# Sobel edge embedding, top-27 token attention, quantised feed-forward block over sixteen images

A Trainium2 kernel in raw Bass, and a series of changes to it. Each change is traced through the code, then its result is given.

Sixteen three-channel images are handled in four groups of four, each image spread over 32 partitions with eight rows per partition. SP loads the images, passes the norms and slots through DRAM to change their layout, and stores `out9`. The vector engine does the gradient, normalisation, top-k and quantisation arithmetic, ScalarE the roots, exponentials and several PSUM copies, and TensorE the matmuls and transposes into eight PSUM banks. Each of these engines runs its own loop over the groups. Named semaphores with cumulative targets in `g` order the engines, and `Chain` makes the vector engine wait after each instruction passed to it.

## The inputs

The reference program's inputs, by name, type and shape:

~~~text
x: float32 [16, 3, 256, 256]
cls_tok: float32 [1, 1, 256]
L0_attn_in_proj_w: float32 [768, 256]
L0_attn_in_proj_b: float32 [768]
L0_attn_out_w: float32 [256, 256]
L0_attn_out_b: float32 [256]
L0_ffn_w1: float32 [1024, 256]
L0_ffn_conv_w: float32 [1024, 1, 3]
L0_ffn_conv_b: float32 [1024]
L0_ffn_w2: float32 [256, 1024]
~~~

## The kernel

This version passes the check below. Parts that the changes do not touch are left out, as marked.

~~~python
from contextlib import ExitStack
import concourse.bass as bass
from concourse import mybir
ALU = mybir.AluOpType
ACT = mybir.ActivationFunctionType
AX = mybir.AxisListType.X
F32 = mybir.dt.float32
F16 = mybir.dt.float16
BF16 = mybir.dt.bfloat16
I32 = mybir.dt.int32
P = 128
B, CH, H, W = 16, 3, 256, 256
D = 256
S = H + 1
TOPK = 27
GB = 4
GROUPS = B // GB
BLK = P // GB
ROWS = H // BLK
ROW9 = ROWS + 1
HALF = ROWS // 2
PADW = W + 2
SLOTS = 32
HEADS, HD = 16, 16
HEADS_HALF = HEADS // 2
FF = 1024
FT = FF // P
DT = D // P
HI_MASK = -4096
QGRID = 1.5 * 2.0 ** 11
RGRID = 1.5 * 2.0 ** 12
ROUND = 1.5 * 2.0 ** 23
TINY = 1e-36
EPS = 1e-5
C_IDENT, C_IOTA, C_MEAN, C_MEANC, C_ONES = 0, 128, 256, 384, 512
C_MASKH = 640
C_COL = C_MASKH + HEADS_HALF
K_NRGRID, K_TINY, K_ROWBASE, K_KEEP, K_FIRST = range(5)
C_WIDTH = C_COL + 5
def constants():
    import numpy as np
    c = np.zeros((P, C_WIDTH), np.float32)
    p = np.arange(P)
    q = np.arange(P)
    c[:, C_IDENT:C_IDENT + P] = np.eye(P)
    c[:, C_IOTA:C_IOTA + P] = q[None]
    same = (p[:, None] // BLK == q[None] // SLOTS) & (q[None] % SLOTS == SLOTS - 1)
    c[:, C_MEAN:C_MEAN + P] = same
    c[:, C_MEANC:C_MEANC + P] = same & (p[:, None] % BLK == 0)
    c[:, C_ONES:C_ONES + P] = 1.0
    c[:, C_MASKH:C_MASKH + HEADS_HALF] = p[:, None] // HD == np.arange(HEADS_HALF)[None]
    c[:, C_COL + K_NRGRID] = -RGRID
    c[:, C_COL + K_TINY] = TINY
    c[:, C_COL + K_ROWBASE] = SLOTS * p + SLOTS - 1
    c[:, C_COL + K_KEEP] = p % SLOTS != SLOTS - 1
    c[:, C_COL + K_FIRST] = p % BLK == 0
    return c
class Chain:
    def __init__(self, eng, sem, base=0):
        self.eng, self.sem, self.base, self.n = eng, sem, base, 0
    def __call__(self, ins):
        self.n += 1
        ins.then_inc(self.sem, 1)
        self.eng.wait_ge(self.sem, self.base + self.n)
def tower_kernel(nc, x, cls_tok, w_in, b_qk, b_v, w_out, b_out, w1, conv_w, conv_b, w2, const, out):
    U_STEPS = 59
    G_STEPS = 199
    IMG_IN = 16 * 3 * GB * CH
    OUT_DONE = 16 * (GB + 1)
    A_STEPS = 4
    with ExitStack() as ctx:
        def sb(name, shape, dt=F32):
            return ctx.enter_context(nc.sbuf_tensor(name, shape, dt))
        def sem(name):
            return ctx.enter_context(nc.semaphore(name))
        banks = [ctx.enter_context(nc.psum_tensor(f"bank{i}", [P, 512], F32)) for i in range(8)]
        cst = sb("cst", [P, C_WIDTH])
        ident = cst[:, C_IDENT:C_IDENT + P]
        iota = cst[:, C_IOTA:C_IOTA + P]
        ones = cst[:, C_ONES:C_ONES + P]
        mask_h = cst[:, C_MASKH:C_MASKH + HEADS_HALF]
        def col(k, n=P):
            return cst[0:n, C_COL + k:C_COL + k + 1]
        identb = sb("identb", [P, P], BF16)
        img = sb("img", [P, CH, ROWS + 2, PADW])
        h9 = sb("h9", [P, ROW9, D])
        y9 = sb("y9", [P, ROW9, D])
        out9 = sb("out9", [P, ROW9, D])
        win = sb("win", [P, DT, 3 * D])
        wout = sb("wout", [P, DT, D])
        w1q = sb("w1q", [P, DT, FF], BF16)
        w2q = sb("w2q", [P, FT, D], BF16)
        bin_col = sb("bin_col", [P, 4])
        bv_row = sb("bv_row", [P, D])
        bo_row = sb("bo_row", [P, D])
        cw = sb("cw", [P, FT, 3])
        cb = sb("cb", [P, FT])
        alpha = sb("alpha", [P, 2])
        e9 = sb("e9", [P, ROW9])
        small = sb("small", [P, 16, ROW9])
# ... lines 101 to 110 left out
        ARENA = [0]
        def take(words):
            a = arena[:, ARENA[0]:ARENA[0] + words]
            ARENA[0] += words
            assert ARENA[0] <= 18 * 1024, ARENA
            return a
        HW = HALF * W
# ... lines 118 to 127 left out
        V = take(2 * D).rearrange("p (t n) -> p t n", t=2)
# ... lines 129 to 150 left out
        e_dram = nc.dram_tensor("e_dram", [P, ROWS], F32).ap()
        s_dram = nc.dram_tensor("s_dram", [P, ROWS], F32).ap()
        c_dram = nc.dram_tensor("c_dram", [P, 1], F32).ap()
        ec_dram = nc.dram_tensor("ec_dram", [1, 1], F32).ap()
        const_in = sem("const_in")
        w1_in, w2_in = sem("w1_in"), sem("w2_in")
        img_in = sem("img_in")
        img_used = sem("img_used")
        pads_zero = sem("pads_zero")
# ... lines 160 to 201 left out
        fq_ready = sem("fq_ready"); o_psum = sem("o_psum"); o_taken = sem("o_taken")
        out_ready = sem("out_ready"); out_done = sem("out_done")
        A0, A1, B0, B1, C0, C1, T0, T1 = banks
        def row_cols(t, j):
            if j == ROWS:
                return t[:, :, 0:1].to_broadcast([P, GB, BLK])
            return t[:, :, 1 + j:1 + j + ROWS * (BLK - 1) + 1:ROWS]
        block = ctx.enter_context(nc.Block())
        @block.sync
        def _(sp):
            def load_images(g, c):
                for b in range(GB):
                    body = x[bass.ds((g * GB + b) * CH + c, 1), :, :].rearrange("o (p r) w -> (o p) r w", r=ROWS)
                    lo = b * BLK
                    sp.dma_start(img[lo:lo + BLK, c, 1:ROWS + 1, 1:W + 1], body).then_inc(img_in, 16)
                    sp.dma_start(img[lo + 1:lo + BLK, c, 0, 1:W + 1],
                                 body[0:BLK - 1, ROWS - 1, :]).then_inc(img_in, 16)
                    sp.dma_start(img[lo:lo + BLK - 1, c, ROWS + 1, 1:W + 1],
                                 body[1:BLK, 0, :]).then_inc(img_in, 16)
            sp.dma_start(cst[:, :], const).then_inc(const_in, 16)
            sp.dma_start(h9[:, ROWS, :], cls_tok[0:1, :].to_broadcast([P, D])).then_inc(const_in, 16)
            sp.wait_ge(pads_zero, 1)
            for c in range(CH):
                load_images(0, c)
            sp.dma_start(stage.rearrange("p (t n) -> p t n", t=DT),
                         w1.rearrange("(t p) n -> p t n", p=P)).then_inc(w1_in, 16)
            sp.dma_start(stage2.rearrange("p (t n) -> p t n", t=FT),
                         w2.rearrange("(t p) n -> p t n", p=P)).then_inc(w2_in, 16)
            sp.dma_start(win[:, :, :], w_in.rearrange("(t p) n -> p t n", p=P)).then_inc(const_in, 16)
            sp.dma_start(wout[:, :, :], w_out.rearrange("(t p) n -> p t n", p=P)).then_inc(const_in, 16)
            sp.dma_start(bin_col[:, :], b_qk).then_inc(const_in, 16)
            sp.dma_start(bv_row[:, :], b_v[0:1, :].to_broadcast([P, D])).then_inc(const_in, 16)
            sp.dma_start(bo_row[:, :], b_out[0:1, :].to_broadcast([P, D])).then_inc(const_in, 16)
            sp.dma_start(cw[:, :, :], conv_w).then_inc(const_in, 16)
            sp.dma_start(cb[:, :], conv_b).then_inc(const_in, 16)
            sp.wait_ge(e_ready, 1)
            sp.dma_start(ec_dram, e9[0:1, ROWS:ROW9]).then_inc(e_out, 16)
            sp.wait_ge(e_out, 16)
            sp.dma_start(topk[:, 0, 0:1], ec_dram.to_broadcast([GB, 1])).then_inc(erow_in, 16)
            def group(g, first=False, last=False):
                if not last:
                    for c in range(CH):
                        sp.wait_ge(img_used, g * CH + c + 1)
                        load_images(g + 1, c)
                sp.wait_ge(e_ready, g + 2)
                sp.dma_start(e_dram, e9[:, 0:ROWS]).then_inc(e_out, 16)
                sp.wait_ge(e_out, g * 16 + 32)
                sp.dma_start(topk[:, 0, 1:S], e_dram.rearrange("(b r) j -> b (r j)", b=GB)).then_inc(erow_in, 16)
                sp.wait_ge(slots_ready, g + 1)
                sp.dma_start(s_dram.rearrange("(b r) j -> b (r j)", b=GB), topk[:, 5, 1:S]).then_inc(slots_out, 16)
                if not first:
                    sp.wait_ge(out_done, g * OUT_DONE)
                sp.dma_start(c_dram.rearrange("(b r) o -> b (r o)", b=GB), clsslot[:, :]).then_inc(slots_out, 16)
                sp.wait_ge(slots_out, g * 32 + 32)
                sp.dma_start(slot9[:, 0:ROWS], s_dram).then_inc(slot9_in, 16)
                sp.dma_start(slot9[:, ROWS:ROW9], c_dram).then_inc(slot9_in, 16)
                sp.wait_ge(out_ready, g + 1)
                for b in range(GB):
                    sp.dma_start(out[bass.ds(g * GB + b, 1), 1:S, :].rearrange("o (p r) d -> (o p) r d", r=ROWS),
                                 out9[b * BLK:(b + 1) * BLK, 0:ROWS, :]).then_inc(out_done, 16)
                sp.dma_start(out[bass.ds(g * GB, GB), 0, :], out9[0:P:BLK, ROWS, :]).then_inc(out_done, 16)
            group(0, first=True)
            with sp.Fori(1, GROUPS - 1) as g:
                group(g)
            group(GROUPS - 1, last=True)
            sp.wait_ge(out_done, GROUPS * OUT_DONE)
        @block.gpsimd
        def _(pool):
            nc.gpsimd.memset(img[:, :, :, :], 0.0).then_inc(pads_zero, 1)
        @block.vector
        def _(dve):
            v = nc.vector
            def settle():
                v.memset(small[:, 14, 0:1], 0.0)
            def bc(a, n):
                return a.unsqueeze(2).to_broadcast([a.shape[0], a.shape[1], n])
            def hi(out_, in_):
                return v.tensor_scalar(out_.bitcast(I32), in_.bitcast(I32), HI_MASK, None, ALU.bitwise_and)
            def tt(o, a, b, op):
                return v.tensor_tensor(o, a, b, op)
            def stt(o, a, s, b, op0, op1):
                return v.scalar_tensor_tensor(out=o, in0=a, scalar=s, in1=b, op0=op0, op1=op1)
            def ordered_sum(step, rows, src, width, o):
                a, b2, c2, d2 = (red[:, k, 0:rows, :] for k in range(4))
                if width == 16:
                    step(v.tensor_reduce(a[:, :, 0:16], src.rearrange("p r (k l) -> p r l k", l=16), AX, ALU.add))
                    f = a.rearrange("p r (m s l) -> p r m s l", m=2, s=2)
                    for m in range(2):
                        step(tt(b2[:, :, 4 * m:4 * m + 4], f[:, :, m, 0, :], f[:, :, m, 1, :], ALU.add))
                    step(tt(c2[:, :, 0:4], b2[:, :, 0:4], b2[:, :, 4:8], ALU.add))
                else:
                    step(v.tensor_reduce(a[:, :, 0:8], src.rearrange("p r (w k) -> p r w k", k=32), AX, ALU.add))
                    step(tt(c2[:, :, 0:4], a[:, :, 0:4], a[:, :, 4:8], ALU.add))
                step(tt(d2[:, :, 0:2], c2[:, :, 0:4:2], c2[:, :, 1:4:2], ALU.add))
                step(tt(o.unsqueeze(2), d2[:, :, 0:1], d2[:, :, 1:2], ALU.add))
            def exact_root(step, val, o, n_root):
                rows = val.shape[1]
# ... lines 299 to 329 left out
                step(tt(q, d, bc(rsd, D), ALU.mult))
                step(hi(qh, q))
                step(tt(ql, q, qh, ALU.subtract))
                step(tt(t, qh, bc(sdh, D), ALU.mult))
                step(tt(d, d, t, ALU.subtract))
                step(tt(t, qh, bc(sdl, D), ALU.mult))
                step(tt(d, d, t, ALU.subtract))
                step(tt(t, ql, bc(sdh, D), ALU.mult))
                step(tt(d, d, t, ALU.subtract))
                step(tt(t, ql, bc(sdl, D), ALU.mult))
                step(tt(d, d, t, ALU.subtract))
                step(tt(d, d, bc(rsd, D), ALU.mult))
                step(tt(yy, q, d, ALU.add))
                step(tt(t, yy, yy, ALU.mult))
                ordered_sum(step, rows, t, 8, ssq)
                v.tensor_scalar(ssq, ssq, 1.0, None, ALU.mult).then_inc(root_in, 1)
                dve.wait_ge(root_in, n_root + 1)
                exact_root(step, ssq, e9[:, lo:hi_], n_root + 1)
                v.tensor_scalar(e9[:, lo:hi_], e9[:, lo:hi_], 1.0, None, ALU.mult).then_inc(e_ready, 1)
            step = Chain(dve, vstep0)
            dve.wait_ge(const_in, 16 * 9)
            step(v.tensor_copy(identb[:, :], ident))
            step(v.tensor_scalar(bo_row[:, :], bo_row[:, :], col(K_KEEP), None, ALU.mult))
            ones_row = topk[:, 7, :]
            step(v.memset(ones_row, 1.0))
            for k, (raw, width, dst) in enumerate(((stage, FF, w1q), (stage2, D, w2q))):
                dve.wait_ge((w1_in, w2_in)[k], 16)
                v.tensor_reduce(alpha[:, k:k + 1], raw, AX, ALU.add, apply_absolute_value=True).then_inc(wabs, 1)
            for k, (raw, dst) in enumerate(((stage, w1q), (stage2, w2q))):
                a = alpha[:, k:k + 1]
                dve.wait_ge(wsum, k + 1)
                step(v.tensor_scalar(a, (C0, C1)[k][:, 0:1], 1.0 / (FF * D), 1e-5, ALU.mult, ALU.max))
                step(v.reciprocal(small[:, 0, 0:1], a))
                step(v.tensor_scalar(raw, raw, small[:, 0, 0:1], ROUND, ALU.mult, ALU.add))
                step(v.tensor_scalar(raw, raw, ROUND, -1.0, ALU.subtract, ALU.max))
                step(v.tensor_scalar(dst.rearrange("p t n -> p (t n)"), raw, 1.0, None, ALU.min))
            step(v.tensor_scalar(alpha[:, :], alpha[:, :], 1.0 / 127.0, None, ALU.mult))
            exact_norm(step, ROWS, ROW9, 1)
            def gradients(c):
                def px(r, n, w):
                    return img[:, bass.ds(c, 1), r:r + n, w:w + W].rearrange("p o r w -> p (o r) w")
                ustep(stt(edge, px(0, ROWS + 2, 1), 2.0, px(0, ROWS + 2, 0), ALU.mult, ALU.add))
                for f in range(2):
                    r = HALF * f
                    gx, gy, t = tmp[f][0:3]
                    ustep(tt(gy, px(r, HALF, 2), edge[:, r + 2:r + 2 + HALF, :], ALU.subtract))
                    ustep(tt(gy, edge[:, r:r + HALF, :], gy, ALU.add))
                    ustep(tt(gy, gy, px(r + 2, HALF, 2), ALU.subtract))
                    ustep(stt(gx, px(r + 1, HALF, 2), 2.0, px(r, HALF, 0), ALU.mult, ALU.subtract))
                    ustep(stt(t, px(r + 1, HALF, 0), -2.0, px(r, HALF, 2), ALU.mult, ALU.add))
                    ustep(tt(t, t, px(r + 2, HALF, 0), ALU.subtract))
                    ustep(tt(gx, gx, t, ALU.add))
                    tt(gx, gx, px(r + 2, HALF, 2), ALU.add).then_inc(grads, 1)
                dve.wait_ge(grads, n2 + 2)
            def hypot(c):
                for f in range(2):
                    a, b, mx, mn, mh, ml, t = tmp[f]
                    dve.wait_ge(mags, n2 + f + 1)
                    ustep(tt(mx, a, b, ALU.max))
                    tt(mn, a, b, ALU.min).then_inc(extremes, 1)
                    dve.wait_ge(extremes, n2 + f + 1)
                    ustep(hi(mh, mx))
                    ustep(tt(ml, mx, mh, ALU.subtract))
# ... lines 393 to 413 left out
                    dve.wait_ge(resid, n2 + f + 1)
                    ustep(stt(t, u, -RGRID, a, ALU.add, ALU.mult))
                for f in range(2):
                    a, b, mx, u, hsq, lsq, t = tmp[f]
                    dve.wait_ge(residsq, n2 + f + 1)
                    ustep(stt(t, t, -2.0, lsq, ALU.mult, ALU.add))
                    stt(b, hsq, 1.0, t, ALU.add, ALU.add).then_inc(arg, 1)
                    dve.wait_ge(arg, n2 + f + 1)
                for f in range(2):
                    rsq, b, mx, y0, x1, s1, xp = tmp[f]
                    sh = sh16[:, f, :, :]
                    dve.wait_ge(roots, n2 + f + 1)
                    ustep(tt(rsq, b, rsq, ALU.subtract))
                    ustep(tt(x1, rsq, y0, ALU.mult))
                    ustep(tt(s1, sh, x1, ALU.add))
                    tt(xp, s1, sh, ALU.subtract).then_inc(rstep, 1)
                    dve.wait_ge(rstep, n2 + f + 1)
                    ustep(stt(x1, sh, 2.0, xp, ALU.mult, ALU.mult))
                    ustep(tt(rsq, rsq, x1, ALU.subtract))
                for f in range(2):
                    rsq, xsq, mx, y0, x1, s1, xp = tmp[f]
                    dve.wait_ge(rstepsq, n2 + f + 1)
                    ustep(tt(rsq, rsq, xsq, ALU.subtract))
                    ustep(tt(rsq, rsq, y0, ALU.mult))
                    ustep(tt(rsq, s1, rsq, ALU.add))
                    ustep(tt(rsq, mx, rsq, ALU.mult))
                    hh = h9[:, f * HALF:(f + 1) * HALF, :]
                    ustep(tt(hh, hh, rsq, ALU.add))
            with dve.Fori(0, GROUPS) as g:
                step = Chain(dve, vstep, g * G_STEPS)
                step(v.memset(h9[:, 0:ROWS, :], 0.0))
                dve.wait_ge(img_in, g * IMG_IN + IMG_IN)
                settle()
                with dve.Fori(0, CH) as c:
                    n = g * CH + c
                    n2 = n * 2
                    ustep = Chain(dve, vstep_u, n * U_STEPS)
                    gradients(c)
                    v.memset(small[:, 15, 0:1], 0.0).then_inc(img_used, 1)
                    dve.wait_ge(img_used, n + 1)
                    hypot(c)
                    settle()
                    assert ustep.n == U_STEPS, ustep.n
                dve.wait_ge(root_in, g * 2 + 2)
                exact_norm(step, 0, ROWS, g * 2 + 3)
                dve.wait_ge(e_ready, g + 2)
                er, ew, gt, eq, cum, slot, tk = (topk[:, k, :] for k in range(7))
                dve.wait_ge(erow_in, g * 16 + 32)
                src = er
                for k in range(4):
                    settle()
                    step(v.max(best[:, k, :], src))
                    if k < 3:
                        settle()
                        step(v.match_replace(ew, best[:, k, :], src, -1.0))
                        src = ew
                kth = best[:, 3, TOPK - 25:TOPK - 24]
                step(v.tensor_scalar(gt, er, kth, None, ALU.is_gt))
                step(v.tensor_reduce(cnt[:, 0:1], gt, AX, ALU.add))
                step(v.tensor_scalar(cnt[:, 0:1], cnt[:, 0:1], -1.0, float(TOPK), ALU.mult, ALU.add))
                step(v.tensor_scalar(eq, er, kth, None, ALU.is_equal))
                step(v.tensor_tensor_scan(cum, ones_row, eq, 0.0, ALU.mult, ALU.add))
                step(stt(tk, cum, cnt[:, 0:1], eq, ALU.is_le, ALU.mult))
                step(tt(tk, tk, gt, ALU.add))
                step(v.tensor_tensor_scan(cum, ones_row, tk, 0.0, ALU.mult, ALU.add))
                step(stt(slot, cum, -float(SLOTS), tk, ALU.add, ALU.mult))
                step(v.tensor_scalar(slot, slot, col(K_ROWBASE, GB), None, ALU.add))
                v.tensor_copy(clsslot[:, :], slot[:, 0:1].to_broadcast([GB, BLK])).then_inc(slots_ready, 1)
                dve.wait_ge(slot9_in, g * 32 + 32)
# ... lines 483 to 486 left out
                for b in range(GB):
# ... lines 488 to 492 left out
                    dve.wait_ge(q_taken, g * 2 + 2)
                    for t in range(DT):
                        ins = tt(qbd[:, t, :, :],
                                 qT[:, t, b * SLOTS:(b + 1) * SLOTS].unsqueeze(1).to_broadcast([P, HEADS_HALF, SLOTS]),
                                 bc(mask_h, SLOTS), ALU.mult)
                        if t == 0:
                            step(ins)
                    ins.then_inc(qbd_ready, 1)
                    for hg in range(4):
                        dve.wait_ge(score_psum, nb * 4 + hg + 1)
                        step(v.tensor_reduce(sm[:, 0, hg:hg + 1], (C0, C1, T0, T1)[hg][:, 0:S], AX, ALU.max, negate=True))
                        v.tensor_scalar(sm[:, 1, hg:hg + 1], sm[:, 0, hg:hg + 1], 0.25, None, ALU.mult).then_inc(score_max, 1)
                    for hg in range(4):
                        dve.wait_ge(exps, nb * 4 + hg + 1)
                        step(v.reciprocal(sm[:, 3, hg:hg + 1], sm[:, 2, hg:hg + 1]))
                        v.tensor_scalar(attn[:, hg, :], attn[:, hg, :], sm[:, 3, hg:hg + 1], None, ALU.mult).then_inc(attn_ready, 1)
                    for t in range(DT):
                        dve.wait_ge(ctx_psum, nb * 2 + t + 1)
                        tt(ctxm, (C0, C1)[t][:, 0:HEADS_HALF * SLOTS].rearrange("p (h q) -> p h q", q=SLOTS),
                           bc(mask_h, SLOTS), ALU.mult).then_inc(ctx_taken, 1)
                        dve.wait_ge(ctx_taken, nb * 2 + t + 1)
                        v.tensor_reduce(ctxT[:, t, b * SLOTS:(b + 1) * SLOTS],
                                        ctxm.rearrange("p h q -> p q h"), AX, ALU.add).then_inc(ctxT_ready, 1)
                        dve.wait_ge(ctxT_ready, nb * 2 + t + 1)
                dve.wait_ge(osel_psum, g + 1)
                step(stt(osel, A0[:, 0:D], col(K_KEEP), bo_row[:, :], ALU.mult, ALU.add))
                dve.wait_ge(mean_taken, g + 1)
                tt(osel, osel, meanB, ALU.add).then_inc(osel_ready, 1)
                for k in range(5):
                    dve.wait_ge(res_psum, g * 5 + k + 1)
                    r0, r1 = 2 * k, min(2 * k + 2, ROW9)
                    tt(out9[:, r0:r1, :], (A1, B0, B1, C0, C1)[k][:, 0:(r1 - r0) * D].rearrange("p (r n) -> p r n", n=D),
                       h9[:, r0:r1, :], ALU.add).then_inc(res_taken, 1)
                dve.wait_ge(res_taken, g * 5 + 5)
                z, zz = ln[0], ln[1]
                mean, var, am, sc, dq = (small[:, k, :] for k in range(5))
                step(v.tensor_reduce(mean, out9[:, :, :], AX, ALU.add))
                step(v.tensor_scalar(mean, mean, 1.0 / D, None, ALU.mult))
                step(tt(z, out9[:, :, :], bc(mean, D), ALU.subtract))
                step(tt(zz, z, z, ALU.mult))
                step(v.tensor_reduce(var, zz, AX, ALU.add))
                v.tensor_scalar(var, var, 1.0 / D, EPS, ALU.mult, ALU.add).then_inc(var2, 1)
                dve.wait_ge(root2, g + 1)
                step(v.reciprocal(sc, am))
                step(tt(z, z, bc(sc, D), ALU.mult))
                step(v.tensor_reduce(am, z, AX, ALU.max, apply_absolute_value=True))
                step(v.tensor_scalar(am, am, 1e-5, None, ALU.max))
                step(v.reciprocal(sc, am))
                step(v.tensor_scalar(sc, sc, 127.0, None, ALU.mult))
                step(v.tensor_scalar(dq, am, alpha[:, 0:1], None, ALU.mult))
                step(tt(z, z, bc(sc, D), ALU.mult))
                v.tensor_scalar(zq[:, :, :], z, ROUND, ROUND, ALU.add, ALU.subtract).then_inc(zq_ready, 1)
                tt(diag[:, :, 0:P], ident.unsqueeze(1).to_broadcast([P, ROW9, P]), bc(dq, P), ALU.mult).then_inc(diag_ready, 1)
                for k in range(3):
                    dve.wait_ge(row_psum, g * 3 + k + 1)
                    bank = (B0, B1, C0)[k]
                    if k < 2:
                        for j in range(4):
                            ins = v.tensor_copy(row_cols(rowB[:, :, :], 4 * k + j),
                                                bank[:, j * P:(j + 1) * P].rearrange("p (b r) -> p b r", b=GB))
                            if j < 3:
                                step(ins)
                    else:
# ... lines 556 to 558 left out
                for b in range(GB):
# ... lines 560 to 574 left out
                    dve.wait_ge(f_ready, g * (GB * FT * 2) + (b + 1) * FT * 2)
                    v.tensor_reduce(fmax[:, :, b, :], f4[:, :, :, b, :].rearrange("p t j r -> p j r t"), AX, ALU.max,
                                    apply_absolute_value=True).then_inc(fmax_ready, 1)
                for k in range(3):
                    dve.wait_ge(fmaxT_psum, g * 3 + k + 1)
                    bank = (T0, T1, C0)[k]
                    nr = (4, 4, 1)[k]
                    v.tensor_reduce(am[:, 4 * k:4 * k + nr], bank[:, 0:nr * P].rearrange("p (r n) -> p r n", n=P),
                                    AX, ALU.max).then_inc(fmaxT_taken, 1)
                dve.wait_ge(fmaxT_taken, g * 3 + 3)
                step(v.tensor_scalar(am, am, 1e-5, None, ALU.max))
                step(v.reciprocal(sc, am))
                step(v.tensor_scalar(sc, sc, 127.0, None, ALU.mult))
# ... lines 588 to 593 left out
                for k in range(5):
                    dve.wait_ge(o_psum, g * 5 + k + 1)
                    r0, r1 = 2 * k, min(2 * k + 2, ROW9)
                    for r in range(r0, r1):
                        ins = stt(out9[:, r, :], (A0, A1, C0, C1, T0)[k][:, (r - r0) * D:(r - r0 + 1) * D],
                                  dq[:, r:r + 1], out9[:, r, :], ALU.mult, ALU.add)
                        if r < r1 - 1:
# ... lines 601 to 608 left out
        def _(act):
            s = nc.scalar
            def roots_of(base, lo, hi_):
                act.wait_ge(root_in, base)
                s.activation(small[:, 2, 0:hi_ - lo], small[:, 1, 0:hi_ - lo], ACT.Sqrt).then_inc(root_seed, 1)
                act.wait_ge(root_in, base + 1)
                s.activation(e9[:, lo:hi_], small[:, 6, 0:hi_ - lo], ACT.Sqrt).then_inc(root_seed, 1)
            act.wait_ge(const_in, 16 * 9)
            roots_of(1, ROWS, ROW9)
            for t in range(DT):
                act.wait_ge(clsT_psum, t + 1)
                s.activation(xT[:, t, :, 0:1], (A0, A1)[t][:, 0:1].unsqueeze(1).to_broadcast([P, GB, 1]),
                             ACT.Copy).then_inc(clsT_taken, 1)
            with act.Fori(0, GROUPS) as g:
                with act.Fori(0, CH) as c:
                    n = g * CH + c
                    n2 = n * 2
                    astep_n = n * A_STEPS
# ... lines 627 to 685 left out
                for b in range(GB):
# ... lines 687 to 691 left out
                    for hg in range(4):
                        act.wait_ge(score_max, nb * 4 + hg + 1)
                        s.activation(attn[:, hg, :], (C0, C1, T0, T1)[hg][:, 0:S], ACT.Exp, scale=0.25,
                                     bias=sm[:, 1, hg:hg + 1], accum_out=sm[:, 2, hg:hg + 1]).then_inc(exps, 1)
                    for f in range(2):
# ... lines 697 to 728 left out
                for k in range(3):
                    act.wait_ge(row2_psum, g * 3 + k + 1)
                    nr = (4, 4, 1)[k]
                    s.activation(s2B[:, 4 * k:4 * k + nr, :, :].rearrange("p j b r -> p (j b r)"),
                                 (B0, B1, C1)[k][:, 0:nr * P], ACT.Copy).then_inc(row2_taken, 1)
        @block.tensor
        def _(pe):
# ... lines 736 to 738 left out
            for k in range(2):
                pe.wait_ge(wabs, k + 1)
                mm((C0, C1)[k][:, 0:1], ones, alpha[:, k:k + 1], start=True, stop=True).then_inc(wsum, 1)
            pe.wait_ge(e_ready, 1)
            for t in range(DT):
                tr((A0, A1)[t][:, 0:P], y9[:, ROWS, t * P:(t + 1) * P], ident).then_inc(clsT_psum, 1)
            with pe.Fori(0, GROUPS) as g:
                pe.wait_ge(e_ready, g + 2)
                pe.wait_ge(clsT_taken, 2)
# ... lines 748 to 778 left out
                for b in range(GB):
# ... lines 780 to 797 left out
                    for hg in range(4):
                        mm((C0, C1, T0, T1)[hg][:, 0:S],
                           qbd[:, hg // 2, 4 * (hg % 2):4 * (hg % 2) + 4, :].rearrange("p h q -> p (h q)"),
                           kT[:, hg // 2, :], start=True, stop=True).then_inc(score_psum, 1)
                    pe.wait_ge(v_taken, nb + 1)
                    for f in range(2):
# ... lines 804 to 812 left out
                    for f in range(2):
                        pe.wait_ge(attnT_taken, nb * 4 + 2 * f + 2)
                        dst = (C0, C1)[f][:, 0:2 * P]
                        for m in range(2):
                            mm(dst, V[:, m, f * P:(f + 1) * P], attnT[:, f, m, :], start=(m == 0), stop=False)
                        mm(dst, V2[0:1, f * P:(f + 1) * P], attnT2[0:1, f, :], start=False, stop=True).then_inc(ctx_psum, 1)
                    pe.wait_ge(attnT_taken, nb * 4 + 4)
                    pe.wait_ge(ctx_taken, nb * 2 + 2)
# ... lines 821 to 825 left out
                for k in range(5):
                    for r in range(2 * k, min(2 * k + 2, ROW9)):
                        ins = mm((A1, B0, B1, C0, C1)[k][:, (r % 2) * D:(r % 2 + 1) * D], onehotT[:, r, :], osel,
                                 start=True, stop=True)
                    ins.then_inc(res_psum, 1)
                pe.wait_ge(zq_ready, g + 1)
# ... lines 832 to 840 left out
                for k in range(3):
                    for j in range((4, 4, 1)[k]):
                        ins = mm((B0, B1, C0)[k][:, j * P:(j + 1) * P], ones, diag[:, 4 * k + j, 0:P], start=True, stop=True)
                    ins.then_inc(row_psum, 1)
                pe.wait_ge(zT_taken, g * 3 + 3)
# ... lines 846 to 856 left out
                for k in range(3):
                    for j in range((4, 4, 1)[k]):
                        ins = tr((T0, T1, C0)[k][:, j * P:(j + 1) * P], fmax[:, 4 * k + j, :, :].rearrange("p b r -> p (b r)"), ident)
                    ins.then_inc(fmaxT_psum, 1)
                pe.wait_ge(diag2_ready, g + 1)
                pe.wait_ge(gd_ready, (g + 1) * (GB * FT))
                for k in range(3):
                    for j in range((4, 4, 1)[k]):
                        ins = mm((B0, B1, C1)[k][:, j * P:(j + 1) * P], ones, onehot[:, 4 * k + j, :], start=True, stop=True)
                    ins.then_inc(row2_psum, 1)
                pe.wait_ge(fq_ready, g + 1)
                pe.wait_ge(fmaxT_taken, g * 3 + 3)
                for k in range(5):
                    for r in range(2 * k, min(2 * k + 2, ROW9)):
                        for t in range(FT):
                            ins = mm((A0, A1, C0, C1, T0)[k][:, (r % 2) * D:(r % 2 + 1) * D],
                                     fq[:, t, r, :], w2q[:, t, :], start=(t == 0), stop=(t == FT - 1))
                    ins.then_inc(o_psum, 1)
                pe.wait_ge(o_taken, g * 5 + 5)
def build(nc, arrays):
    def inp(name, shape):
        return nc.dram_tensor(name, shape, F32, kind="ExternalInput").ap()
    args = [inp(n, a.shape) for n, a in arrays.items()]
    out = nc.dram_tensor("out", (B, S, D), F32, kind="ExternalOutput").ap()
    tower_kernel(nc, *args, out)
def kernel(x, cls_tok, L0_attn_in_proj_w, L0_attn_in_proj_b, L0_attn_out_w, L0_attn_out_b,
           L0_ffn_w1, L0_ffn_conv_w, L0_ffn_conv_b, L0_ffn_w2):
    import numpy as np
    import concourse.bacc as bacc
    from concourse.bass_utils import run_bass_kernel_spmd
    def lay(a, shape=None, t=False):
        a = np.asarray(a)
        a = a.T if t else a.reshape(shape)
        return np.ascontiguousarray(a)
    arrays = {
        "x": lay(x, (B * CH, H, W)),
        "cls_tok": lay(cls_tok, (1, D)),
        "w_in": lay(L0_attn_in_proj_w, t=True),
        "b_qk": lay(np.asarray(L0_attn_in_proj_b)[:2 * D].reshape(2 * DT, P), t=True),
        "b_v": lay(np.asarray(L0_attn_in_proj_b)[2 * D:], (1, D)),
        "w_out": lay(L0_attn_out_w, t=True),
        "b_out": lay(L0_attn_out_b, (1, D)),
        "w1": lay(L0_ffn_w1, t=True),
        "conv_w": np.ascontiguousarray(np.asarray(L0_ffn_conv_w).reshape(FT, P, 3).transpose(1, 0, 2)),
        "conv_b": lay(np.asarray(L0_ffn_conv_b).reshape(FT, P), t=True),
        "w2": lay(L0_ffn_w2, t=True),
        "const": constants(),
    }
    nc = bacc.Bacc("TRN2", target_bir_lowering=False, num_devices=1)
    build(nc, arrays)
    r = run_bass_kernel_spmd(nc, [arrays], core_ids=[0])
    return r.results[0]["out"]
~~~

## The check

Each version is built for the chip and then run in the instruction-level simulator with its race detector on. The run must end, and the outputs must be finite and agree with the reference within bounds. A version can fail by a data race (a PSUM bank conflict among them), a semaphore race, a deadlock, NaN or inf, wrong values, a read of memory that it has not written, or a refusal by the build. The simulator fills memory that was never written with NaN and refuses most reads of bytes that still belong to an earlier tile.

## Change 1, to the kernel above

~~~diff
--- before.py
+++ after.py
@@ -260,11 +260,10 @@
                     sp.dma_start(out[bass.ds(g * GB + b, 1), 1:S, :].rearrange("o (p r) d -> (o p) r d", r=ROWS),
                                  out9[b * BLK:(b + 1) * BLK, 0:ROWS, :]).then_inc(out_done, 16)
                 sp.dma_start(out[bass.ds(g * GB, GB), 0, :], out9[0:P:BLK, ROWS, :]).then_inc(out_done, 16)
-            group(0, first=True)
-            with sp.Fori(1, GROUPS - 1) as g:
+            with sp.Fori(0, GROUPS - 1) as g:
                 group(g)
             group(GROUPS - 1, last=True)
-            sp.wait_ge(out_done, GROUPS * OUT_DONE)
+            sp.wait_ge(out_done, GROUPS * 80)
         @block.gpsimd
         def _(pool):
             nc.gpsimd.memset(img[:, :, :, :], 0.0).then_inc(pads_zero, 1)
~~~

The change drops the peeled `group(0, first=True)` call, runs `sp.Fori` from 0 so that group 0 takes the default `first=False` path, and writes the last `out_done` target as `GROUPS * 80`. Two things are to be checked: whether `sp.wait_ge(out_done, g * OUT_DONE)` can be satisfied when `g` is 0, and whether the increments of `out_done` over all groups total exactly `GROUPS * 80`.

`sp.Fori(0, GROUPS - 1)` runs `group(g)` for g = 0, 1 and 2, and `group(GROUPS - 1, last=True)` runs group 3, so each of the four groups is issued once. Without `first`, group 0 reaches `sp.wait_ge(out_done, g * OUT_DONE)` with a target of 0, and a semaphore is never below 0. At g = 1 the target is 80, which is the count of group 0's stores. SP issued them earlier in its own program, and group 1's stores come later, so nothing else can meet the target. The wait can be satisfied in every group.

A group issues four stores of `out9[b * BLK:(b + 1) * BLK, 0:ROWS, :]` and one of `out9[0:P:BLK, ROWS, :]`. Each adds 16 to `out_done`, so a group adds 5 × 16 = 80 and four groups add 320. `OUT_DONE` is `16 * (GB + 1)`, also 80. `GROUPS * 80` is 320, so the last wait needs every store to complete and asks for nothing beyond them.

Verdict: it passes the check.

Result: the version passed the check.

## Change 2, on top of change 1

~~~diff
--- before.py
+++ after.py
@@ -238,7 +238,7 @@
             sp.dma_start(ec_dram, e9[0:1, ROWS:ROW9]).then_inc(e_out, 16)
             sp.wait_ge(e_out, 16)
             sp.dma_start(topk[:, 0, 0:1], ec_dram.to_broadcast([GB, 1])).then_inc(erow_in, 16)
-            def group(g, first=False, last=False):
+            def group(g, last=False):
                 if not last:
                     for c in range(CH):
                         sp.wait_ge(img_used, g * CH + c + 1)
@@ -249,8 +249,6 @@
                 sp.dma_start(topk[:, 0, 1:S], e_dram.rearrange("(b r) j -> b (r j)", b=GB)).then_inc(erow_in, 16)
                 sp.wait_ge(slots_ready, g + 1)
                 sp.dma_start(s_dram.rearrange("(b r) j -> b (r j)", b=GB), topk[:, 5, 1:S]).then_inc(slots_out, 16)
-                if not first:
-                    sp.wait_ge(out_done, g * OUT_DONE)
                 sp.dma_start(c_dram.rearrange("(b r) o -> b (r o)", b=GB), clsslot[:, :]).then_inc(slots_out, 16)
                 sp.wait_ge(slots_out, g * 32 + 32)
                 sp.dma_start(slot9[:, 0:ROWS], s_dram).then_inc(slot9_in, 16)
~~~

The change removes the `first` parameter of `group` and the `out_done` wait that stood before the `c_dram` store. Two things are to be checked: whether the vector engine's first write of `out9` in a group is still ordered after the previous group's stores from `out9` have completed, and whether each rewrite of `c_dram` is still ordered after the previous group's load of it into `slot9`.

In group g the vector engine first writes `out9` well after `dve.wait_ge(erow_in, g * 16 + 32)`. SP issues that group's `erow_in` load only after `sp.wait_ge(e_out, g * 16 + 32)`, the full count of the `ec_dram` store and g + 1 `e_dram` stores. The `e_dram` store follows the previous group's five `out9` stores on SP's queue and spans 128 partitions, so all 16 DMA engines post an increment. The Trainium skill's page "DMA: Bandwidth & Descriptors" states that such an increment lands only after every earlier write from its engine. The `out9` stores have thus written their data, and so finished reading `out9`, before it is overwritten.

The two slot loads of a group add 32 to `slot9_in`, and the vector engine waits for `g * 32 + 32`. Only after that, in the next group, does its copy into `clsslot` raise `slots_ready`. SP's `c_dram` store stands behind `sp.wait_ge(slots_ready, g + 1)`, so each rewrite follows the finished load. The closing wait still collects 4 × 5 × 16 = 320.

Verdict: it passes the check.

Result: the version passed the check.

## Change 3, on top of change 2

~~~diff
--- before.py
+++ after.py
@@ -66,7 +66,6 @@
     U_STEPS = 59
     G_STEPS = 199
     IMG_IN = 16 * 3 * GB * CH
-    OUT_DONE = 16 * (GB + 1)
     A_STEPS = 4
     with ExitStack() as ctx:
         def sb(name, shape, dt=F32):
@@ -439,7 +438,6 @@
             with dve.Fori(0, GROUPS) as g:
                 step = Chain(dve, vstep, g * G_STEPS)
                 step(v.memset(h9[:, 0:ROWS, :], 0.0))
-                dve.wait_ge(img_in, g * IMG_IN + IMG_IN)
                 settle()
                 with dve.Fori(0, CH) as c:
                     n = g * CH + c
@@ -518,6 +516,8 @@
                 for k in range(5):
                     dve.wait_ge(res_psum, g * 5 + k + 1)
                     r0, r1 = 2 * k, min(2 * k + 2, ROW9)
+                    if k == 0:
+                        dve.wait_ge(out_done, g * 80)
                     tt(out9[:, r0:r1, :], (A1, B0, B1, C0, C1)[k][:, 0:(r1 - r0) * D].rearrange("p (r n) -> p r n", n=D),
                        h9[:, r0:r1, :], ALU.add).then_inc(res_taken, 1)
                 dve.wait_ge(res_taken, g * 5 + 5)
~~~

The change deletes the vector engine's wait on `img_in` at the head of each group and adds a wait on `out_done` before the first `out9` write, removing the constant `OUT_DONE`. Two things are to be checked: whether `out_done` at `g * 80` covers every earlier group's stores from `out9`, and whether the reads of `img` in `gradients` are ordered after the `load_images` transfers that fill it.

A group issues four row stores and one class-row store from `out9`, which add 5 × 16 = 80 to `out_done`. The new wait needs `g * 80`, the total of all earlier groups, and group g's own stores stand behind `sp.wait_ge(out_ready, g + 1)`. This place holds.

The images arrive by 12 transfers per channel, 144 in all, adding 2304 to `img_in`. The deleted line was the only printed wait on it. The reads in `gradients` still follow the data. The Trainium skill's page "DMA: Bandwidth & Descriptors" says that a completion increment lands after every earlier write from its engine. The `win` load, on all 16 engines, follows group 0's images and is awaited through `const_in`. The `e_dram` store does the same for the next group's images, through `e_out` and `erow_in`.

What fails is the semaphore itself. SP closes with a wait on `out_done` alone, no printed line waits on `img_in` any more, and increments of it up to 2304 are still unclaimed when the program ends. The check counts that as a semaphore race, although a chip's pixels would be in place.

Verdict: it fails with a semaphore race.

Result: the version failed with a semaphore race.

~~~text
SemaphoreRace: The program ends on core 0 but no engine of the core is ordered after these semaphore increments. Wait for each on core 0 before the program ends (a plain Pool drain also waits for Pool's own DMAs):
  semaphore $103 img_in: SP (I-56) (incremented it to 32), SP (I-57) (incremented it to 48), SP (I-58) (incremented it to 64), 139 more, and last SP (I-333) (incremented it to 2304)
~~~
